# Macaron transformer block with ternary feed-forwards and causal rotary attention

A Trainium2 kernel in Tile, and a series of changes to it. Each change is traced through the code, then its result is given.

The kernel keeps 4096 tokens in eight SBUF blocks `xs[i]` and runs a feed-forward, sixteen causal attention sequences and a second feed-forward over them. A feed-forward step issues `up` for one of eight hidden chunks and `down` for the chunk two steps earlier, with activations split into a `high` and a `rest` part against ternary weights. Attention is cut into eight `slot` calls per sequence: `scores` fills PSUM, `weigh` writes the exponentials of one head pair into a `pT` tile, and `attend` multiplies four such tiles with `vals`, whose column of ones yields the softmax sums. The wrappers `tensor`, `vector`, `scalar`, `gpsimd` and `sync` keep each engine's instructions issued through them in the order of the code. Semaphores and slot releases are generated from the tile accesses, so a write to a reused slot waits for every accessor of the tile that held it.

## The reference

~~~python
import numpy as np
import jax
import jax.numpy as jnp
def _softmax(x, axis=-1):
    return jax.nn.softmax(x, axis=axis)
def _gelu(x):
    return jax.nn.gelu(x, approximate=True)
def _silu(x):
    return jax.nn.silu(x)
def _sigmoid(x):
    return jax.nn.sigmoid(x)
def _layernorm(x, axis=-1, eps=1e-05):
    m = jnp.mean(x, axis=axis, keepdims=True)
    v = jnp.var(x, axis=axis, keepdims=True)
    return (x - m) / jnp.sqrt(v + eps)
def _scatter_add(tgt, idx, src, axis=0):
    return tgt.at[idx].add(src)
def _segment_sum(src, seg, n):
    return jax.ops.segment_sum(src, seg, n)
kernel_name = 'mk_macaron_d1_jaxref_r8_b32a26'
def setup_inputs(seed: int=0):
    np.random.seed(seed)
    _w = jnp.asarray
    def _L0_attn_setup():
        import jax, jax.numpy as jnp
        import numpy as np
        D_MODEL = 256
        N_HEADS = 16
        HEAD_DIM = D_MODEL // N_HEADS
        ROPE_THETA = 10000.0
        BATCH = 2
        SEQ_LEN = 256
        def _apply_rope(x):
            S = x.shape[2]
            inv_freq = 1.0 / ROPE_THETA ** (jnp.arange(0, HEAD_DIM, 2, dtype=jnp.float32) / HEAD_DIM)
            t = jnp.arange(S, dtype=jnp.float32)
            freqs = jnp.outer(t, inv_freq)
            cos = jnp.cos(freqs)
            sin = jnp.sin(freqs)
            x1 = x[..., 0::2]
            x2 = x[..., 1::2]
            rot = jnp.stack([x1 * cos - x2 * sin, x1 * sin + x2 * cos], axis=-1)
            return rot.reshape(x.shape)
        key = jax.random.key(seed)
        ks = jax.random.split(key, 5)
        scale = 1.0 / np.sqrt(D_MODEL)
        x = jax.random.normal(ks[0], (BATCH, SEQ_LEN, D_MODEL), dtype=jnp.float32)
        Wq = jax.random.normal(ks[1], (D_MODEL, D_MODEL), dtype=jnp.float32) * scale
        Wk = jax.random.normal(ks[2], (D_MODEL, D_MODEL), dtype=jnp.float32) * scale
        Wv = jax.random.normal(ks[3], (D_MODEL, D_MODEL), dtype=jnp.float32) * scale
        Wo = jax.random.normal(ks[4], (D_MODEL, D_MODEL), dtype=jnp.float32) * scale
        return {'x': x, 'Wq': Wq, 'Wk': Wk, 'Wv': Wv, 'Wo': Wo}
    _L0_attn_in = _L0_attn_setup()
    def _L0_ffn_setup():
        import jax, jax.numpy as jnp
        import numpy as np
        EPS = 1e-08
        def _bit_quant(w):
            scale = jnp.maximum(jnp.mean(jnp.abs(w)), EPS)
            w_ternary = jnp.clip(jnp.round(w / scale), -1.0, 1.0)
            return w + jax.lax.stop_gradient(w_ternary - w)
        key = jax.random.key(seed)
        k = jax.random.split(key, 5)
        emb, dff = (256, 1024)
        B, S = (4, 256)
        x = jax.random.normal(k[0], (B, S, emb), dtype=jnp.float32)
        w1 = jax.random.normal(k[1], (dff, emb), dtype=jnp.float32) * 0.02
        b1 = jax.random.normal(k[2], (dff,), dtype=jnp.float32) * 0.02
        w2 = jax.random.normal(k[3], (emb, dff), dtype=jnp.float32) * 0.02
        b2 = jax.random.normal(k[4], (emb,), dtype=jnp.float32) * 0.02
        return {'x': x, 'w1': w1, 'b1': b1, 'w2': w2, 'b2': b2}
    _L0_ffn_in = _L0_ffn_setup()
    _d = {'L0_attn_x': _L0_attn_in['x'], 'L0_attn_Wq': _L0_attn_in['Wq'], 'L0_attn_Wk': _L0_attn_in['Wk'], 'L0_attn_Wv': _L0_attn_in['Wv'], 'L0_attn_Wo': _L0_attn_in['Wo'], 'L0_ffn_w1': _L0_ffn_in['w1'], 'L0_ffn_b1': _L0_ffn_in['b1'], 'L0_ffn_w2': _L0_ffn_in['w2'], 'L0_ffn_b2': _L0_ffn_in['b2']}
    _x0 = _d['L0_attn_x']
    _d['L0_attn_x'] = jax.random.normal(jax.random.fold_in(jax.random.key(seed), 1), (16, 256, 256), dtype=_x0.dtype)
    del _x0
    return _d
def reference(L0_attn_x, L0_attn_Wq, L0_attn_Wk, L0_attn_Wv, L0_attn_Wo, L0_ffn_w1, L0_ffn_b1, L0_ffn_w2, L0_ffn_b2):
    def _L0_attn_ref(x, Wq, Wk, Wv, Wo):
        import jax, jax.numpy as jnp
        import numpy as np
        D_MODEL = 256
        N_HEADS = 16
        HEAD_DIM = D_MODEL // N_HEADS
        ROPE_THETA = 10000.0
        BATCH = 2
        SEQ_LEN = 256
        def _apply_rope(x):
            S = x.shape[2]
            inv_freq = 1.0 / ROPE_THETA ** (jnp.arange(0, HEAD_DIM, 2, dtype=jnp.float32) / HEAD_DIM)
            t = jnp.arange(S, dtype=jnp.float32)
            freqs = jnp.outer(t, inv_freq)
            cos = jnp.cos(freqs)
            sin = jnp.sin(freqs)
            x1 = x[..., 0::2]
            x2 = x[..., 1::2]
            rot = jnp.stack([x1 * cos - x2 * sin, x1 * sin + x2 * cos], axis=-1)
            return rot.reshape(x.shape)
        B, S, _ = x.shape
        q = (x @ Wq.T).reshape(B, S, N_HEADS, HEAD_DIM).transpose(0, 2, 1, 3)
        k = (x @ Wk.T).reshape(B, S, N_HEADS, HEAD_DIM).transpose(0, 2, 1, 3)
        v = (x @ Wv.T).reshape(B, S, N_HEADS, HEAD_DIM).transpose(0, 2, 1, 3)
        q = _apply_rope(q)
        k = _apply_rope(k)
        scores = jnp.einsum('bhqd,bhkd->bhqk', q, k) / np.sqrt(HEAD_DIM).astype(np.float32)
        causal = jnp.tril(jnp.ones((S, S), dtype=bool))
        scores = jnp.where(causal, scores, -jnp.inf)
        attn = jax.nn.softmax(scores, axis=-1)
        out = jnp.einsum('bhqk,bhkd->bhqd', attn, v)
        out = out.transpose(0, 2, 1, 3).reshape(B, S, N_HEADS * HEAD_DIM)
        return out @ Wo.T
    def _L0_ffn_ref(x, w1, b1, w2, b2):
        import jax, jax.numpy as jnp
        import numpy as np
        EPS = 1e-08
        def _bit_quant(w):
            scale = jnp.maximum(jnp.mean(jnp.abs(w)), EPS)
            w_ternary = jnp.clip(jnp.round(w / scale), -1.0, 1.0)
            return w + jax.lax.stop_gradient(w_ternary - w)
        w1q = _bit_quant(w1)
        w2q = _bit_quant(w2)
        h = jnp.einsum('bsd,fd->bsf', x, w1q) + b1
        h = jax.nn.gelu(h, approximate=False)
        return jnp.einsum('bsf,df->bsd', h, w2q) + b2
    x = L0_attn_x
    x = x + 0.5 * _L0_ffn_ref(_layernorm(x, axis=-1), L0_ffn_w1, L0_ffn_b1, L0_ffn_w2, L0_ffn_b2)
    x = x + _L0_attn_ref(_layernorm(x, axis=-1), L0_attn_Wq, L0_attn_Wk, L0_attn_Wv, L0_attn_Wo)
    x = x + 0.5 * _L0_ffn_ref(_layernorm(x, axis=-1), L0_ffn_w1, L0_ffn_b1, L0_ffn_w2, L0_ffn_b2)
    return x
_drawn_inputs = setup_inputs
def setup_inputs(seed=0):
    import zlib
    import numpy as np
    out = dict(_drawn_inputs(seed))
    spreads = {}
    factors = {'L0_attn_Wq': 8.0,
     'L0_attn_Wk': 8.0,
     'L0_attn_Wv': 8.0,
     'L0_attn_Wo': 8.0,
     'L0_ffn_b1': 8.0,
     'L0_ffn_b2': 200.0}
    for name, (base, spread) in spreads.items():
        noise = np.random.default_rng([zlib.crc32(name.encode()), seed]).standard_normal(out[name].shape)
        drawn = base * np.exp(spread * noise) if base else spread * noise
        out[name] = jnp.asarray(drawn.astype(out[name].dtype))
    for name, factor in factors.items():
        out[name] = (out[name] * factor).astype(out[name].dtype)
    return out
~~~

## The kernel

This version passes the check below.

~~~python
from contextlib import ExitStack
import concourse.bass as bass
import concourse.tile as tile
from concourse import mybir
from concourse.masks import make_causal_mask, make_identity
from concourse._compat import with_exitstack
FP = mybir.dt.float32
FR = mybir.dt.float32r
AF = mybir.ActivationFunctionType
ALU = mybir.AluOpType
AX = mybir.AxisListType
PSUM = bass.MemoryType.PSUM
P = 128
D = 256
KC = D // P
FF = 1024
NFC = FF // P
H = 16
HD = D // H
S = 256
LN_EPS = 1e-5
QUANT_EPS = 1e-8
MASKED = -1e30
@with_exitstack
def kernel_body(
    ctx: ExitStack,
    tc: tile.TileContext,
    x: bass.AP,
    wqkvT: bass.AP,
    woT: bass.AP,
    w1T: bass.AP,
    b1T: bass.AP,
    w2T: bass.AP,
    b2: bass.AP,
    rope_c: bass.AP,
    rope_s: bass.AP,
    out: bass.AP,
):
    nc = tc.nc
    NT = x.shape[0]
    NB = NT // S
    NTILE = NT // P
    BT = 4
    TB = BT * P
    NBLK = NT // TB
    const = ctx.enter_context(tc.tile_pool(name="const", bufs=1))
    state = ctx.enter_context(tc.tile_pool(name="state", bufs=1))
    small = ctx.enter_context(tc.tile_pool(name="small", bufs=4))
    fp = ctx.enter_context(tc.tile_pool(name="ffn", bufs=2))
    pp = ctx.enter_context(tc.tile_pool(name="proj", bufs=2))
    hp = ctx.enter_context(tc.tile_pool(name="heads", bufs=2))
    prp = ctx.enter_context(tc.tile_pool(name="probs", bufs=5))
    ps_w = ctx.enter_context(tc.tile_pool(name="ps_w", bufs=2, space=PSUM))
    ps_m = ctx.enter_context(tc.tile_pool(name="ps_m", bufs=2, space=PSUM))
    ps_mm = ctx.enter_context(tc.tile_pool(name="ps_mm", bufs=2, space=PSUM))
    w1q = const.tile([P, KC, FF], FR, name="w1q")
    w2q = const.tile([P, NFC, D], FR, name="w2q")
    wqk = const.tile([P, KC, 2, 2, 4, 2, HD], FP, name="wqk")
    wv = const.tile([P, KC, D], FP, name="wv")
    wo = const.tile([P, KC, D], FP, name="wo")
    b1_sb = const.tile([P, NFC], FP, name="b1_sb")
    b2_sb = const.tile([P, D], FP, name="b2_sb")
    cos_sb = const.tile([P, 2, HD], FP, name="cos_sb")
    sin_sb = const.tile([P, 2, HD], FP, name="sin_sb")
    xs = [state.tile([P, BT, D], FP, name=f"x_{i}") for i in range(NBLK)]
    flat1, flat2 = (state.tile([P, 2 * FF], FP, name=f"w_{n}") for n in range(2))
    w1 = flat1.rearrange("p (k f) -> p k f", k=KC)
    w2 = flat2.rearrange("p (k d) -> p k d", k=NFC)
    def load_x(i, t0=0, t1=BT, queue=nc.sync):
        rows = slice(i * TB + t0 * P, i * TB + t1 * P)
        queue.dma_start(
            out=xs[i][:, t0:t1, :], in_=x[rows, :].rearrange("(n p) d -> p n d", p=P)
        )
    for t, queue in ((0, nc.sync), (2, nc.scalar)):
        load_x(0, t, t + 2, queue)
    for k, queue in enumerate((nc.sync, nc.scalar)):
        queue.dma_start(out=w1[:, k, :], in_=w1T[k * P : (k + 1) * P, :])
    nc.sync.dma_start(out=b1_sb, in_=b1T)
    nc.sync.dma_start(out=w2, in_=w2T.rearrange("(k p) d -> p k d", p=P))
    nc.sync.dma_start(out=b2_sb, in_=b2.to_broadcast([P, D]))
    for i in range(1, NBLK):
        load_x(i)
    for k in range(KC):
        rows = slice(k * P, (k + 1) * P)
        nc.sync.dma_start(out=wv[:, k, :], in_=wqkvT[rows, 2 * D :])
        for at in range(0, 2 * D, 4 * HD):
            n, j, e = at // D, at // P % 2, at // (4 * HD) % 2
            nc.sync.dma_start(
                out=wqk[:, k, n, j, :, e, :],
                in_=wqkvT[rows, at : at + 4 * HD].rearrange("p (r d) -> p r d", d=HD),
            )
    nc.sync.dma_start(out=wo, in_=woT.rearrange("(k p) f -> p k f", p=P))
    nc.sync.dma_start(out=cos_sb, in_=rope_c.rearrange("(c p) d -> p c d", p=P))
    nc.sync.dma_start(out=sin_sb, in_=rope_s.rearrange("(c p) d -> p c d", p=P))
    ident = const.tile([P, P], FP, name="ident")
    make_identity(nc, ident)
    averaging = const.tile([P, P], FP, name="averaging")
    nc.gpsimd.memset(averaging, 1.0 / (D * FF))
    mask_q = const.tile([P, S], FP, name="mask_q")
    nc.gpsimd.memset(mask_q[:, 0:P], 0.0)
    make_causal_mask(nc, mask_q[:, P:S], mask_val=MASKED)
    mask_k = const.tile([P, P], FP, name="mask_k")
    nc.gpsimd.memset(mask_k, 0.0)
    nc.gpsimd.affine_select(
        out=mask_k,
        in_=mask_k,
        compare_op=ALU.is_ge,
        fill=MASKED,
        base=0,
        pattern=[[1, P]],
        channel_multiplier=-1,
    )
    power = const.tile([P, BT], FP, name="power")
    nc.gpsimd.memset(power, -0.5)
    warm = const.tile([P, 1], FP, name="warm")
    nc.scalar.activation(warm, power[:, 0:1], AF.Gelu)
    vals = [state.tile([P, 2, H, 32], FP, name=f"vals_{i}") for i in range(2)]
    for v in vals:
        nc.gpsimd.memset(v, 0.0)
        nc.gpsimd.memset(v[:, :, :, HD : HD + 1], 1.0)
    maxes = [state.tile([P, 2, 2, P], FP, name=f"maxes_{i}") for i in range(2)]
    for v in maxes:
        nc.gpsimd.memset(v, 0.0)
    mv = [state.tile([P, NTILE, 2], FP, name=f"mv_{i}") for i in range(3)]
    rstd = [state.tile([P, NTILE], FP, name=f"rstd_{i}") for i in range(3)]
    class InOrder:
        def __init__(self, engine):
            self.engine = engine
        def __getattr__(self, name):
            def traced(*args, **kwargs):
                return tc.keep_in_program_order(getattr(self.engine, name)(*args, **kwargs))
            return traced
    tensor, vector, scalar, gpsimd, sync = (
        InOrder(engine) for engine in (nc.tensor, nc.vector, nc.scalar, nc.gpsimd, nc.sync)
    )
    def tokens(n):
        return xs[n // BT][:, n % BT, :]
    def stats(ln, n):
        st = small.tile([P, 6], FP, name="st")
        vector.bn_stats(st, tokens(n))
        vector.bn_aggr(mv[ln][:, n, :], st)
    def finish_stats(ln, first, n):
        var = small.tile([P, BT], FP, name="var")
        gpsimd.tensor_scalar(
            var[:, 0:n], mv[ln][:, first : first + n, 1], LN_EPS, 1.0, ALU.add, ALU.mult
        )
        gpsimd.tensor_tensor(
            rstd[ln][:, first : first + n], var[:, 0:n], power[:, 0:n], ALU.pow
        )
    def normalize(ln, n, to, engine=None):
        (engine or vector).tensor_scalar(
            to,
            tokens(n),
            mv[ln][:, n, 0:1],
            rstd[ln][:, n : n + 1],
            ALU.subtract,
            ALU.mult,
        )
    half = [small.tile([P, 2], FP, name=f"half_{n}", bufs=1) for n in range(2)]
    totals = [small.tile([P, 2], FP, name=f"totals_{n}", bufs=1) for n in range(2)]
    def sizes(n):
        for k in range(2):
            part = (flat1, flat2)[n][:, k * FF : (k + 1) * FF]
            total = totals[n][:, k : k + 1]
            if n == 0:
                vector.tensor_reduce(total, part, AX.X, ALU.add, apply_absolute_value=True)
            else:
                size = w2q[:, k * NFC // 2 : (k + 1) * NFC // 2, :]
                scalar.activation(
                    size.rearrange("p k d -> p (k d)"), part, AF.Abs, accum_out=total
                )
    def threshold(n):
        mean = ps_mm.tile([P, 1], FP, name="mm")
        for k in range(2):
            total = totals[n][:, k : k + 1]
            tensor.matmul(mean, averaging, total, start=(k == 0), stop=(k == 1))
        for k, factor in enumerate((0.5, -0.5)):
            vector.tensor_scalar(
                half[n][:, k : k + 1], mean, QUANT_EPS, factor, ALU.max, ALU.mult
            )
    def signs(n, of):
        w, to = of((w1, w2)[n]), of((w1q, w2q)[n])
        vector.tensor_scalar(to, w, half[n][:, 1:2], None, ALU.is_lt)
        vector.scalar_tensor_tensor(
            to, w, half[n][:, 0:1], to.bitcast(FP), ALU.is_gt, ALU.subtract
        )
    cosT = const.tile([P, S], FP, name="cosT")
    sinT = const.tile([P, S], FP, name="sinT")
    own = [const.tile([P, 1], FP, name=f"own_{e}") for e in range(2)]
    one = [const.tile([P, 1], FP, name=f"one_{e}") for e in range(2)]
    def make_tables():
        tp = ps_mm.tile([P, 2, S], FP, name="mm")
        for n, table in enumerate((cos_sb, sin_sb)):
            wide = small.tile([P, 2, P // HD, HD], FP, name="wide", bufs=2)
            gpsimd.tensor_copy(wide, table.unsqueeze(2).to_broadcast([P, 2, P // HD, HD]))
            for c in range(2):
                tensor.transpose(
                    tp[:, n, c * P : (c + 1) * P],
                    wide[:, c, :, :].rearrange("p h d -> p (h d)"),
                    ident,
                )
        scalar.copy(cosT, tp[:, 0, :])
        scalar.copy(sinT, tp[:, 1, :])
        columns = ident.rearrange("p (r e d) -> p r e d", e=2, d=HD)
        for e in range(2):
            vector.tensor_reduce(own[e], columns[:, :, e, :], AX.XY, ALU.add)
            vector.tensor_reduce(one[e], columns[:, :, 1 - e, 0:1], AX.XY, ALU.add)
    LATE = 2
    def ffn(ln, after):
        xn, xnT, hT, ys = {}, {}, {}, {}
        def measure(i):
            if ln == 0:
                for t in range(BT):
                    stats(0, i * BT + t)
                finish_stats(0, i * BT, BT)
        def prepare(i, engine=None):
            xn[i] = fp.tile([P, BT, D], FP, name="xn", bufs=1)
            for t in range(BT):
                normalize(ln, i * BT + t, xn[i][:, t, :], engine)
            xnT[i] = [fp.tile([P, KC, TB], FR, name=f"xnT_{n}") for n in range(2)]
        def add_bias(i):
            gpsimd.tensor_add(xs[i], xs[i], b2_sb.unsqueeze(1).to_broadcast([P, BT, D]))
        def turn_in(i, k):
            tp = ps_mm.tile([P, TB], FP, name="mm")
            for t in range(BT):
                tensor.transpose(
                    tp[:, t * P : (t + 1) * P], xn[i][:, t, k * P : (k + 1) * P], ident
                )
            high, rest = (xnT[i][n][:, k, :] for n in range(2))
            scalar.copy(high, tp)
            return lambda: vector.tensor_sub(rest, tp, high.bitcast(FP))
        def up(i, f):
            h = ps_m.tile([P, TB], FP, name="m")
            for n in range(2):
                for k in range(KC):
                    tensor.matmul(
                        h,
                        w1q[:, k, f * P : (f + 1) * P],
                        xnT[i][n][:, k, :],
                        start=(n == 0 and k == 0),
                        stop=(n == 1 and k == KC - 1),
                    )
            high = fp.tile([P, TB], FR, name="h_high", bufs=LATE + 3)
            rest = fp.tile([P, TB], FR, name="h_rest", bufs=LATE + 3)
            whole = fp.tile([P, TB], FP, name="h_whole", bufs=3)
            scalar.activation(high, h, AF.Gelu, bias=b1_sb[:, f : f + 1])
            scalar.activation(whole, h, AF.Gelu, bias=b1_sb[:, f : f + 1])
            engine = gpsimd if f in (1, 3, 5) and not (ln == 0 and i >= NBLK - 2) else vector
            engine.tensor_sub(rest, whole, high.bitcast(FP))
            hT[i, f] = (high, rest)
        def down(i, f):
            if f == 0 and ln == 2 and i == NBLK - 1:
                ys[i] = [ps_mm.tile([P, 2, D], FP, name="mm") for t in range(0, BT, 2)]
            elif f == 0:
                y = ps_w.tile([P, BT, D], FP, name="w")
                ys[i] = [y[:, t : t + 2, :] for t in range(0, BT, 2)]
            parts = hT.pop((i, f))
            order = [(t, n) for t in range(BT) for n in range(2)]
            if ln == 2 and (i, f) == (NBLK - 1, NFC - 1):
                order = [(t, n) for n in range(2) for t in range(BT)]
            for t, n in order:
                tensor.matmul(
                    ys[i][t // 2][:, t % 2, :],
                    parts[n][:, t * P : (t + 1) * P],
                    w2q[:, f, :],
                    start=(f == 0 and n == 0 and t % 2 == 0),
                    stop=(f == NFC - 1 and n == 1 and t % 2 == 1),
                )
            if f == NFC - 1:
                for t in range(0, BT, 2):
                    xt = xs[i][:, t : t + 2, :]
                    vector.scalar_tensor_tensor(
                        xt, ys[i][t // 2], 0.5, xt, ALU.mult, ALU.add
                    )
                for t in range(0, BT, 2):
                    after(i, t)
        def begin():
            measure(0)
            if ln == 0:
                sizes(0)
            prepare(0)
            if ln == 0:
                threshold(0)
                signs(0, lambda w: w[:, :, 0 : FF // 2])
            for k in range(KC):
                turn_in(0, k)()
            if ln == 0:
                signs(0, lambda w: w[:, :, FF // 2 :])
                sizes(1)
        def step(u):
            i, f = divmod(u, NFC)
            if i < NBLK:
                up(i, f)
                if ln == 0 and u == 0:
                    threshold(1)
                if ln == 0 and u in (0, 3):
                    part = slice(0, NFC // 2) if u == 0 else slice(NFC // 2, NFC)
                    signs(1, lambda w: w[:, part, :])
                if ln == 0 and u == 4:
                    gpsimd.tensor_scalar(b2_sb, b2_sb, 0.5, 0.0, ALU.mult, ALU.add)
                if u == 1:
                    measure(1)
                if ln == 0 and f >= 4 and i + 2 < NBLK:
                    stats(0, (i + 2) * BT + f - 4)
                    if f == NFC - 1:
                        finish_stats(0, (i + 2) * BT, BT)
                if i + 1 < NBLK:
                    if f == 3:
                        prepare(i + 1)
                    if f in (5, 6):
                        turn_in(i + 1, f - 5)()
                if f == (0 if ln == 0 and i >= NBLK - 2 else 1 if ln == 2 and i == NBLK - 1 else 6):
                    add_bias(i)
            if u >= LATE:
                down(*divmod(u - LATE, NFC))
            if ln == 0 and u == 2 * NFC + 2:
                make_tables()
            if ln == 0 and u < (NBLK - 1) * NFC and later:
                later.pop(0)()
        return begin, step, prepare, turn_in
    FFN_STEPS = NBLK * NFC + LATE
    later = []
    def after_first(i, t):
        todo = [lambda n=n: stats(1, i * BT + t + n) for n in range(2)]
        if t == BT - 2:
            todo.append(lambda: finish_stats(1, i * BT, BT))
        later.extend(todo)
    xn_a, xnT, qT, kT, o, oT, y_a = {}, {}, {}, {}, {}, {}, {}
    pT, sums = {}, {}
    raw, pair = (
        [flat1[:, at : at + 2 * S].rearrange("p (n s) -> p n s", n=2) for at in range(k, k + 4 * S, 2 * S)]
        for k in (0, 4 * S)
    )
    qk = [flat2[:, at : at + 2 * S].rearrange("p (n s) -> p n s", n=2) for at in (0, 2 * S)]
    def ready_x(b, engine=gpsimd):
        xn_a[b] = pp.tile([P, 2, D], FP, name="xn_a", bufs=1)
        for c in range(2):
            normalize(1, 2 * b + c, xn_a[b][:, c, :], engine)
    def turn_x(b):
        tp = ps_mm.tile([P, KC, S], FP, name="mm")
        for k in range(KC):
            for c in range(2):
                tensor.transpose(
                    tp[:, k, c * P : (c + 1) * P], xn_a[b][:, c, k * P : (k + 1) * P], ident
                )
        xnT[b] = pp.tile([P, KC, S], FP, name="xnT_a", bufs=3)
        scalar.copy(xnT[b], tp)
    def project_qk(b, j):
        to = ps_mm.tile([P, 2, S], FP, name="mm")
        for n in range(2):
            for k in range(KC):
                tensor.matmul(
                    to[:, n, :],
                    wqk[:, k, n, j].rearrange("p r e d -> p (r e d)"),
                    xnT[b][:, k, :],
                    start=(k == 0),
                    stop=(k == KC - 1),
                )
        scalar.copy(raw[j], to)
        for n in range(2):
            sync.dma_start(out=pair[j][n::2], in_=raw[j][1 - n :: 2])
    def rotate(b, j, part):
        if part == 0:
            gpsimd.tensor_mul(qk[j], raw[j], cosT.unsqueeze(1).to_broadcast([P, 2, S]))
            return
        gpsimd.tensor_mul(pair[j], pair[j], sinT.unsqueeze(1).to_broadcast([P, 2, S]))
        gpsimd.tensor_add(qk[j], qk[j], pair[j])
    def spread(b, j, e):
        if (j, e) == (0, 0):
            qT[b] = hp.tile([P, 4, S], FP, name="qT", bufs=3)
            kT[b] = hp.tile([P, 4, S], FP, name="kT", bufs=3)
        g = 2 * j + e
        scalar.activation(qT[b][:, g, :], qk[j][:, 0, :], AF.Identity, scale=own[e])
        scalar.activation(
            kT[b][:, g, :], qk[j][:, 1, :], AF.Identity, bias=one[e], scale=own[e]
        )
    def project_v(b, c):
        v = ps_mm.tile([P, D], FP, name="mm")
        for k in range(KC):
            tensor.matmul(
                v,
                xnT[b][:, k, c * P : (c + 1) * P],
                wv[:, k, :],
                start=(k == 0),
                stop=(k == KC - 1),
            )
        scalar.copy(vals[b % 2][:, c, :, 0:HD], v.rearrange("p (h d) -> p h d", d=HD))
    def turn_max(b, j):
        tp = ps_mm.tile([P, S], FP, name="mm")
        for c in range(2):
            tensor.transpose(tp[:, c * P : (c + 1) * P], maxes[b % 2][:, c, j, :], ident)
        mT = hp.tile([P, S], FP, name="mT")
        scalar.copy(mT, tp)
        for e in range(2):
            rows = slice(HD * (1 - e), P, 32)
            sync.dma_start(out=qT[b][rows, 2 * j + e, :], in_=mT[rows, :])
    def scores(bw, pw, bm, pm):
        w = m = None
        if bw is not None:
            w = ps_w.tile([P, 2, 512], FP, name="w")
        if bm is not None and bw is None:
            both = ps_w.tile([P, 2, 512], FP, name="w")
            m = [both[:, j, :] for j in range(2)]
        elif bm is not None:
            m = [ps_m.tile([P, 512], FP, name="m") for j in range(2)]
        for c in range(2):
            for j in range(2):
                if w is not None:
                    h = 2 * pw + j
                    rows, g = slice(32 * (h % 4), 32 * (h % 4) + 32), h // 4
                    tensor.matmul(
                        w[:, j, c * S : S + c * P],
                        kT[bw][rows, g, c * P : (c + 1) * P],
                        qT[bw][rows, g, c * P : S],
                        start=(c == 0),
                        stop=(c == 1),
                    )
                if m is not None:
                    h = 2 * pm + j
                    rows, g = slice(32 * (h % 4), 32 * (h % 4) + 32), h // 4
                    tensor.matmul(
                        m[j][:, c * P : c * P + (c + 1) * P],
                        qT[bm][rows, g, c * P : (c + 1) * P],
                        kT[bm][rows, g, 0 : (c + 1) * P],
                        start=(c == 0),
                        stop=(c == 1),
                    )
        if m is not None:
            for j in range(2):
                h = 2 * pm + j
                at = 32 * (h % 4) + HD * (1 - h // 4 % 2)
                for c in range(2):
                    cols = (c + 1) * P
                    vector.tensor_tensor_reduce(
                        out=pp.tile([P, S], FP, name="masked")[:, 0:cols],
                        in0=m[j][:, c * P : c * P + cols],
                        in1=mask_q[:, S - cols : S],
                        scale=-1.0,
                        scalar=-MASKED,
                        op0=ALU.add,
                        op1=ALU.min,
                        accum_out=maxes[bm % 2][:, c, h // 8, at : at + 1],
                    )
        def weigh():
            at = w.rearrange("p h (d w) -> p h d w", w=2 * P)[:, :, :, 0:P]
            mask = mask_k.unsqueeze(1).unsqueeze(1).to_broadcast([P, 2, 2, P])
            vector.tensor_add(at, at, mask)
            pT[bw, pw] = prp.tile([P, 2, S + P], FP, name="pT")
            scalar.activation(pT[bw, pw], w[:, :, 0 : S + P], AF.Exp, scale=HD**-0.5)
        return weigh if w is not None else lambda: None
    def attend(b, half):
        av = ps_mm.tile([P, 2, S], FP, name="mm")
        for n in range(2):
            g = 2 * half + n
            for c in range(2):
                for r in range(4):
                    tensor.matmul(
                        av[32 * r : 32 * r + 32, n, c * P : S],
                        vals[b % 2][:, c, 4 * g + r, :],
                        pT[b, 2 * g + r // 2][:, r % 2, c * S : S + c * P],
                        start=(c == 0),
                        stop=(c == 1),
                    )
        sums[b, half] = pp.tile([P, 2, S], FP, name="avs")
        scalar.copy(sums[b, half], av)
    def divide(b, half):
        if half == 0:
            o[b] = pp.tile([P, 2, H, HD], FP, name="o")
        tp = ps_mm.tile([P, 2, 8, 32], FP, name="mm")
        for c in range(2):
            for n in range(2):
                tensor.transpose(
                    tp[:, c, 4 * n : 4 * n + 4, :].rearrange("p h d -> p (h d)"),
                    sums[b, half][:, n, c * P : (c + 1) * P],
                    ident,
                )
        inv = pp.tile([P, 2, 8, 1], FP, name="inv")
        vector.reciprocal(inv, tp[:, :, :, HD : HD + 1])
        vector.tensor_mul(
            o[b][:, :, 8 * half : 8 * half + 8, :],
            tp[:, :, :, 0:HD],
            inv.to_broadcast([P, 2, 8, HD]),
        )
    def turn_out(b):
        tp = ps_mm.tile([P, KC, S], FP, name="mm")
        for k in range(KC):
            for c in range(2):
                tensor.transpose(
                    tp[:, k, c * P : (c + 1) * P],
                    o[b][:, c, 8 * k : 8 * k + 8, :].rearrange("p h d -> p (h d)"),
                    ident,
                )
        oT[b] = pp.tile([P, KC, S], FP, name="oT")
        scalar.copy(oT[b], tp)
    def project_out(b):
        y = y_a[b] = ps_mm.tile([P, 2, D], FP, name="mm")
        for c in range(2):
            for k in range(KC):
                tensor.matmul(
                    y[:, c, :],
                    oT[b][:, k, c * P : (c + 1) * P],
                    wo[:, k, :],
                    start=(k == 0),
                    stop=(k == KC - 1),
                )
    def add_out(b):
        at = 2 * b % BT
        xt = xs[2 * b // BT][:, at : at + 2, :]
        vector.tensor_add(xt, y_a[b], xt)
    def last_stats(b):
        for c in range(2):
            stats(2, 2 * b + c)
        finish_stats(2, 2 * b, 2)
    VALUES = {0: (8, 10), 1: (5, 7), NB - 1: (1, 3)}
    def slot(b, p, more=lambda: None):
        bw, bm = (n if 0 <= n < NB else None for n in (b - 1, b))
        up, now, past, last = (n if 0 <= n < NB else None for n in (b + 1, b, b - 1, b - 2))
        if p == 0 and 0 <= b - 3 < NB:
            add_out(b - 3)
        weigh = scores(bw, p, bm, p ^ 1)
        if p == 0 and last is not None:
            attend(last, 1)
        if p == 1 and past is not None:
            turn_max(past, 1)
        if p == 5:
            if now is not None:
                turn_max(now, 0)
            if last is not None:
                turn_out(last)
        for n, at in ((past, p + 8), (now, p)):
            slots = VALUES.get(n, (2, 6))
            if n is not None and at in slots:
                project_v(n, slots.index(at))
        if p in (1, 3) and up is not None:
            project_qk(up, p // 2)
        if p in (2, 3, 4, 5) and up is not None:
            rotate(up, p // 2 - 1, p % 2)
        if p == 4 and past is not None:
            attend(past, 0)
        if p == 6 and b + 2 < NB:
            turn_x(b + 2)
        if p == 7:
            if last is not None:
                project_out(last)
            if b + 3 < NB:
                ready_x(b + 3)
            if up is not None:
                spread(up, 0, 0)
        more()
        weigh()
        if p == 2 and last is not None:
            divide(last, 1)
        if p == 5 and past is not None:
            divide(past, 0)
        if p == 0 and 0 <= b - 3 < NB:
            last_stats(b - 3)
        for n, at in ((up, {7: (0, 1)}), (now, {2: (1, 0), 3: (1, 1)})):
            if n is not None and p in at:
                spread(n, *at[p])
        if b >= 1 and p % 2 == 1 and later:
            later.pop(0)()
    head = [
        lambda: (turn_x(0), ready_x(1, vector)),
        lambda: project_qk(0, 0),
        lambda: (rotate(0, 0, 0), project_qk(0, 1)),
        lambda: (turn_x(1), rotate(0, 0, 1), rotate(0, 1, 0), ready_x(2, vector)),
        lambda: rotate(0, 1, 1),
        lambda: (spread(0, 0, 0), spread(0, 0, 1)),
    ] + [lambda p=p: slot(0, p) for p in range(8)]
    begin, step, *_ = ffn(0, after_first)
    begin()
    for u in range(FFN_STEPS):
        step(u)
        if u == (NBLK - 3) * NFC + 6:
            ready_x(0, vector)
        if u >= FFN_STEPS - len(head):
            head[u - (FFN_STEPS - len(head))]()
    for b in range(1, NB - 1):
        for p in range(8):
            slot(b, p)
    def store(i, t):
        parts = [(t, 2, nc.sync)]
        if (i, t) == (NBLK - 1, BT - 2):
            parts = [(t, 1, nc.sync), (t + 1, 1, nc.scalar)]
        for at, n, queue in parts:
            rows = slice(i * TB + at * P, i * TB + (at + n) * P)
            queue.dma_start(
                out=out[rows, :].rearrange("(n p) d -> p n d", p=P), in_=xs[i][:, at : at + n, :]
            )
    begin, step, prepare, turn_in = ffn(2, store)
    rest = []
    for p in range(8):
        made = []
        slot(NB - 1, p, lambda: made.append(turn_in(0, p - 5)) if p in (5, 6) else None)
        for do in rest:
            do()
        rest = made
        if p == 0:
            prepare(0, gpsimd)
    a, z = NB - 2, NB - 1
    add_out(NB - 3)
    ahead = {
        0: lambda: (turn_max(z, 1), attend(a, 1)),
        4: lambda: turn_out(a),
        5: lambda: attend(z, 0),
        6: lambda: project_out(a),
    }
    behind = {
        2: lambda: (divide(a, 1), last_stats(NB - 3)),
        7: lambda: (add_out(a), last_stats(a), divide(z, 0)),
    }
    for p in range(8):
        weigh = scores(z, p, None, None)
        ahead.get(p, lambda: None)()
        weigh()
        behind.get(p, lambda: None)()
    tail = [
        lambda: attend(z, 1),
        lambda: divide(z, 1),
        lambda: turn_out(z),
        lambda: project_out(z),
        lambda: (add_out(z), last_stats(z)),
    ]
    for u in range(FFN_STEPS):
        step(u)
        if u < len(tail):
            tail[u]()
def _rope_tables():
    import numpy as np
    inv_freq = (
        1.0 / np.float32(10000.0) ** (np.arange(0, HD, 2, dtype=np.float32) / np.float32(HD))
    ).astype(np.float32)
    freqs = np.outer(np.arange(S, dtype=np.float32), inv_freq).astype(np.float32)
    cos, sin = np.cos(freqs), np.sin(freqs)
    c = np.stack([cos, cos], axis=-1).reshape(S, HD)
    s = np.stack([-sin, sin], axis=-1).reshape(S, HD)
    return np.ascontiguousarray(c, np.float32), np.ascontiguousarray(s, np.float32)
def kernel(**inputs):
    import numpy as np
    import concourse.bacc as bacc
    from concourse.bass_utils import run_bass_kernel_spmd
    a = {name: np.asarray(v) for name, v in inputs.items()}
    x = a["L0_attn_x"]
    rope_c, rope_s = _rope_tables()
    arrays = {
        "x": x.reshape(-1, D),
        "wqkvT": np.concatenate(
            [a["L0_attn_Wq"].T, a["L0_attn_Wk"].T, a["L0_attn_Wv"].T], axis=1
        ),
        "woT": a["L0_attn_Wo"].T,
        "w1T": a["L0_ffn_w1"].T,
        "b1T": a["L0_ffn_b1"].reshape(NFC, P).T,
        "w2T": a["L0_ffn_w2"].T,
        "b2": a["L0_ffn_b2"].reshape(1, D),
        "rope_c": rope_c,
        "rope_s": rope_s,
    }
    arrays = {f"in_{name}_dram": np.ascontiguousarray(v) for name, v in arrays.items()}
    nc = bacc.Bacc("TRN2", target_bir_lowering=False, num_devices=1)
    args = [
        nc.dram_tensor(name, v.shape, mybir.dt.from_np(v.dtype), kind="ExternalInput").ap()
        for name, v in arrays.items()
    ]
    args.append(nc.dram_tensor("out_0_dram", (x.shape[0] * S, D), FP, kind="ExternalOutput").ap())
    with tile.TileContext(nc) as tc:
        kernel_body(tc, *args)
    r = run_bass_kernel_spmd(nc, [arrays], core_ids=[0])
    return r.results[0]["out_0_dram"].reshape(x.shape)
~~~

## The check

Each version is built for the chip and then run in the instruction-level simulator with its race detector on. The run must end, and the outputs must be finite and agree with the reference within bounds. A version can fail by a data race (a PSUM bank conflict among them), a semaphore race, a deadlock, NaN or inf, wrong values, a read of memory that it has not written, or a refusal by the build. The simulator fills memory that was never written with NaN and refuses most reads of bytes that still belong to an earlier tile. Tile gives a tile its slot at its first write; tiles of one tag take their slots in the order in which the code first writes them, while other ready work may be reordered; a deadlock over slots is found when the kernel is built.

## Change 1, to the kernel above

~~~diff
--- before.py
+++ after.py
@@ -49,7 +49,7 @@
     fp = ctx.enter_context(tc.tile_pool(name="ffn", bufs=2))
     pp = ctx.enter_context(tc.tile_pool(name="proj", bufs=2))
     hp = ctx.enter_context(tc.tile_pool(name="heads", bufs=2))
-    prp = ctx.enter_context(tc.tile_pool(name="probs", bufs=5))
+    prp = ctx.enter_context(tc.tile_pool(name="probs", bufs=7))
     ps_w = ctx.enter_context(tc.tile_pool(name="ps_w", bufs=2, space=PSUM))
     ps_m = ctx.enter_context(tc.tile_pool(name="ps_m", bufs=2, space=PSUM))
     ps_mm = ctx.enter_context(tc.tile_pool(name="ps_mm", bufs=2, space=PSUM))
~~~

The change raises `bufs` of the `probs` pool from five to seven, so seven `pT` tiles can be live at once. Two things are to be checked: whether all SBUF pools together still fit in a partition with two more `pT` slots, and whether each `pT` slot is handed on only after the `attend` that reads its earlier tile.

`probs` serves one tag, `pT`, whose tile `[P, 2, S + P]` takes 2 × 384 × 4 bytes, or 3 KiB per partition, so `bufs=7` asks for 21 KiB. The pools opened before it, with small tiles rounded up to 32 bytes, take 30.0 KiB (`const`), 61.1 (`state`), 2.4 (`small`), 46.0 (`ffn`), 22.1 (`proj`) and 26.0 (`heads`), together 187.6 KiB. The Trainium skill's page "SBUF — State Buffer" gives 208 KiB of a trn2 partition as usable after the DMA-descriptor scratch. That leaves at most 20.4 KiB, which is less than 21.

In `slot`, `attend(past, 0)` at `p == 4` reads pairs 0 to 3, and `attend(last, 1)` at `p == 0` reads pairs 4 to 7, each traced before that call's `weigh()`. A slot is released only after every accessor of its tile, so the hand-over holds with seven slots.

The space does not hold. `probs` is the last SBUF pool opened, so the shortage falls on it and the kernel cannot be built.

Verdict: the build refuses it.

Result: the version was refused by the build.

~~~text
ValueError: Not enough space for pool "probs" with 21 kb per partition, max_allocated=0 in MemoryType.SB. There was 20.25 kb per partition left
  Pool allocated at kernel.py:52
  line 666, in kernel: kernel_body(tc, *args)
~~~

## Change 2, to the kernel above

~~~diff
--- before.py
+++ after.py
@@ -116,8 +116,7 @@
     nc.scalar.activation(warm, power[:, 0:1], AF.Gelu)
     vals = [state.tile([P, 2, H, 32], FP, name=f"vals_{i}") for i in range(2)]
     for v in vals:
-        nc.gpsimd.memset(v, 0.0)
-        nc.gpsimd.memset(v[:, :, :, HD : HD + 1], 1.0)
+        nc.gpsimd.memset(v, 1.0)
     maxes = [state.tile([P, 2, 2, P], FP, name=f"maxes_{i}") for i in range(2)]
     for v in maxes:
         nc.gpsimd.memset(v, 0.0)
@@ -245,7 +244,7 @@
             whole = fp.tile([P, TB], FP, name="h_whole", bufs=3)
             scalar.activation(high, h, AF.Gelu, bias=b1_sb[:, f : f + 1])
             scalar.activation(whole, h, AF.Gelu, bias=b1_sb[:, f : f + 1])
-            engine = gpsimd if f in (1, 3, 5) and not (ln == 0 and i >= NBLK - 2) else vector
+            engine = gpsimd if f in (1, 3, 5) and not (ln == 0 and i == NBLK - 1) else vector
             engine.tensor_sub(rest, whole, high.bitcast(FP))
             hT[i, f] = (high, rest)
         def down(i, f):
~~~

The change fills the `vals` tiles wholly with 1.0 and lets `gpsimd` compute `h_rest` for three chunks of block `NBLK - 2` in the first feed-forward. Two things are to be checked: whether columns of `vals` past `HD` reach no value that `divide` reads, and whether the `gpsimd` subtractions fit among that engine's in-order work without a circular wait.

`project_v` overwrites columns 0 to 15 of every head in `vals`, so after the single memset columns 16 to 31 hold 1.0. In `attend` they give output rows 16 to 31 of each group of 32, all equal to the finite sum of the probabilities. From `tp`, `divide` reads only `tp[:, :, :, HD : HD + 1]`, still that sum, and `tp[:, :, :, 0:HD]`. Columns 17 to 31 meet only zeros of `ident` in the values read.

`NBLK` is 8, so the moved subtractions belong to block 6, at steps 49, 51 and 53. They read `whole` and `high`, SBUF tiles written by the two `scalar.activation` lines just above. `h_rest` has `LATE + 3` = 5 slots: the tile of step u needs that of u - 5 released, whose reader `down` is traced in step u - 3.

Neighbouring `gpsimd` work, `add_bias(6)` at step 48, `finish_stats` in step 53 and `rotate(0, 0, 0)` at step 54, waits only for lines traced before it. Every wait points backwards, so no circle forms.

Verdict: it passes the check.

Result: the version passed the check.

## Change 3, to the kernel above

~~~diff
--- before.py
+++ after.py
@@ -49,7 +49,7 @@
     fp = ctx.enter_context(tc.tile_pool(name="ffn", bufs=2))
     pp = ctx.enter_context(tc.tile_pool(name="proj", bufs=2))
     hp = ctx.enter_context(tc.tile_pool(name="heads", bufs=2))
-    prp = ctx.enter_context(tc.tile_pool(name="probs", bufs=5))
+    prp = ctx.enter_context(tc.tile_pool(name="probs", bufs=6))
     ps_w = ctx.enter_context(tc.tile_pool(name="ps_w", bufs=2, space=PSUM))
     ps_m = ctx.enter_context(tc.tile_pool(name="ps_m", bufs=2, space=PSUM))
     ps_mm = ctx.enter_context(tc.tile_pool(name="ps_mm", bufs=2, space=PSUM))
~~~

The change raises `bufs` of the `probs` pool from five to six, giving `pT` one more slot. Two things are to be checked: whether the SBUF pools together still fit in a partition with the added `pT` slot, and whether `attend` still reads each `pT` tile before its slot passes to a later `weigh`.

A `pT` tile is `[P, 2, S + P]` in fp32, 3 KiB per partition, so six slots take 18 KiB. The other SBUF pools take 30.0 KiB (`const`), 61.1 (`state`), 2.4 (`small`), 46.0 (`ffn`), 22.1 (`proj`) and 26.0 (`heads`), together 187.6 KiB. The Trainium skill's page "SBUF — State Buffer" gives 208 KiB usable on trn2, which leaves about 20.4 KiB. The pool fits with more than 2 KiB over.

With six slots a `weigh` needs the tile written six before it to be released. Pairs 0 to 3 of a sequence follow pairs 2 to 5 of the one before, pairs 4 and 5 follow its pairs 6 and 7, and pairs 6 and 7 follow their own pairs 0 and 1.

In `slot` the readers are `attend(past, 0)` at `p == 4` and `attend(last, 1)` at `p == 0`, traced before `weigh()`. In the last loop they are `attend(a, 1)` in `ahead[0]` and `attend(z, 0)` in `ahead[5]`, again before `weigh()`. Each tile's reader therefore precedes the write that reuses its slot.

Verdict: it passes the check.

Result: the version passed the check.

## Change 4, on top of change 3

~~~diff
--- before.py
+++ after.py
@@ -162,7 +162,7 @@
         for k in range(2):
             part = (flat1, flat2)[n][:, k * FF : (k + 1) * FF]
             total = totals[n][:, k : k + 1]
-            if n == 0:
+            if n == 0 and k == 0:
                 vector.tensor_reduce(total, part, AX.X, ALU.add, apply_absolute_value=True)
             else:
                 size = w2q[:, k * NFC // 2 : (k + 1) * NFC // 2, :]
@@ -229,8 +229,9 @@
             high, rest = (xnT[i][n][:, k, :] for n in range(2))
             scalar.copy(high, tp)
             return lambda: vector.tensor_sub(rest, tp, high.bitcast(FP))
-        def up(i, f):
-            h = ps_m.tile([P, TB], FP, name="m")
+        first = {}
+        def up_first(i, f, to=None):
+            h = first[i, f] = ps_m.tile([P, TB], FP, name="m") if to is None else to
             for n in range(2):
                 for k in range(KC):
                     tensor.matmul(
@@ -240,12 +241,16 @@
                         start=(n == 0 and k == 0),
                         stop=(n == 1 and k == KC - 1),
                     )
+        def up(i, f):
+            if (i, f) not in first:
+                up_first(i, f)
+            h = first.pop((i, f))
             high = fp.tile([P, TB], FR, name="h_high", bufs=LATE + 3)
             rest = fp.tile([P, TB], FR, name="h_rest", bufs=LATE + 3)
             whole = fp.tile([P, TB], FP, name="h_whole", bufs=3)
             scalar.activation(high, h, AF.Gelu, bias=b1_sb[:, f : f + 1])
             scalar.activation(whole, h, AF.Gelu, bias=b1_sb[:, f : f + 1])
-            engine = gpsimd if f in (1, 3, 5) and not (ln == 0 and i >= NBLK - 2) else vector
+            engine = gpsimd if f in (1, 3, 5) and not (ln == 0 and i == NBLK - 1) else vector
             engine.tensor_sub(rest, whole, high.bitcast(FP))
             hT[i, f] = (high, rest)
         def down(i, f):
@@ -317,7 +322,7 @@
                 make_tables()
             if ln == 0 and u < (NBLK - 1) * NFC and later:
                 later.pop(0)()
-        return begin, step, prepare, turn_in
+        return begin, step, prepare, turn_in, up_first
     FFN_STEPS = NBLK * NFC + LATE
     later = []
     def after_first(i, t):
@@ -359,12 +364,13 @@
         scalar.copy(raw[j], to)
         for n in range(2):
             sync.dma_start(out=pair[j][n::2], in_=raw[j][1 - n :: 2])
-    def rotate(b, j, part):
-        if part == 0:
+    def rotate(b, j, *parts):
+        if 0 in parts:
             gpsimd.tensor_mul(qk[j], raw[j], cosT.unsqueeze(1).to_broadcast([P, 2, S]))
-            return
-        gpsimd.tensor_mul(pair[j], pair[j], sinT.unsqueeze(1).to_broadcast([P, 2, S]))
-        gpsimd.tensor_add(qk[j], qk[j], pair[j])
+        if 1 in parts:
+            gpsimd.tensor_mul(pair[j], pair[j], sinT.unsqueeze(1).to_broadcast([P, 2, S]))
+        if 2 in parts:
+            gpsimd.tensor_add(qk[j], qk[j], pair[j])
     def spread(b, j, e):
         if (j, e) == (0, 0):
             qT[b] = hp.tile([P, 4, S], FP, name="qT", bufs=3)
@@ -534,13 +540,13 @@
         if p in (1, 3) and up is not None:
             project_qk(up, p // 2)
         if p in (2, 3, 4, 5) and up is not None:
-            rotate(up, p // 2 - 1, p % 2)
+            rotate(up, p // 2 - 1, *((1, 2) if p % 2 else (0,)))
         if p == 4 and past is not None:
             attend(past, 0)
         if p == 6 and b + 2 < NB:
             turn_x(b + 2)
         if p == 7:
-            if last is not None:
+            if last is not None and b < NB - 1:
                 project_out(last)
             if b + 3 < NB:
                 ready_x(b + 3)
@@ -559,22 +565,31 @@
                 spread(n, *at[p])
         if b >= 1 and p % 2 == 1 and later:
             later.pop(0)()
-    head = [
-        lambda: (turn_x(0), ready_x(1, vector)),
-        lambda: project_qk(0, 0),
-        lambda: (rotate(0, 0, 0), project_qk(0, 1)),
-        lambda: (turn_x(1), rotate(0, 0, 1), rotate(0, 1, 0), ready_x(2, vector)),
-        lambda: rotate(0, 1, 1),
-        lambda: (spread(0, 0, 0), spread(0, 0, 1)),
-    ] + [lambda p=p: slot(0, p) for p in range(8)]
+    head = {
+        38: lambda: ready_x(0, vector),
+        40: lambda: turn_x(0),
+        41: lambda: ready_x(1, vector),
+        42: lambda: project_qk(0, 0),
+        44: lambda: rotate(0, 0, 0),
+        45: lambda: turn_x(1),
+        46: lambda: project_qk(0, 1),
+        47: lambda: rotate(0, 0, 1),
+        48: lambda: rotate(0, 0, 2),
+        50: lambda: (rotate(0, 1, 0), spread(0, 0, 0)),
+        52: lambda: (rotate(0, 1, 1), spread(0, 0, 1)),
+        55: lambda: rotate(0, 1, 2),
+        56: lambda: ready_x(2, vector),
+    }
+    HEAD = 59
     begin, step, *_ = ffn(0, after_first)
     begin()
     for u in range(FFN_STEPS):
         step(u)
-        if u == (NBLK - 3) * NFC + 6:
-            ready_x(0, vector)
-        if u >= FFN_STEPS - len(head):
-            head[u - (FFN_STEPS - len(head))]()
+        head.get(u, lambda: None)()
+        if u >= HEAD:
+            slot(0, u - HEAD)
+    for p in range(FFN_STEPS - HEAD, 8):
+        slot(0, p)
     for b in range(1, NB - 1):
         for p in range(8):
             slot(b, p)
@@ -587,7 +602,7 @@
             queue.dma_start(
                 out=out[rows, :].rearrange("(n p) d -> p n d", p=P), in_=xs[i][:, at : at + n, :]
             )
-    begin, step, prepare, turn_in = ffn(2, store)
+    begin, step, prepare, turn_in, up_first = ffn(2, store)
     rest = []
     for p in range(8):
         made = []
@@ -598,24 +613,31 @@
         if p == 0:
             prepare(0, gpsimd)
     a, z = NB - 2, NB - 1
-    add_out(NB - 3)
     ahead = {
-        0: lambda: (turn_max(z, 1), attend(a, 1)),
-        4: lambda: turn_out(a),
-        5: lambda: attend(z, 0),
-        6: lambda: project_out(a),
+        0: lambda: project_out(NB - 3),
+        1: lambda: turn_max(z, 1),
     }
     behind = {
-        2: lambda: (divide(a, 1), last_stats(NB - 3)),
-        7: lambda: (add_out(a), last_stats(a), divide(z, 0)),
+        0: lambda: add_out(NB - 3),
+        1: lambda: prepare(1, gpsimd),
+        2: lambda: attend(a, 1),
+        3: lambda: up_first(0, 0),
+        4: lambda: (divide(a, 1), last_stats(NB - 3)),
+        5: lambda: (up_first(0, 1), turn_out(a)),
+        6: lambda: (turn_in(1, 0)(), attend(z, 0)),
+        7: lambda: (turn_in(1, 1)(), project_out(a), add_out(a), divide(z, 0), last_stats(a)),
     }
     for p in range(8):
         weigh = scores(z, p, None, None)
         ahead.get(p, lambda: None)()
         weigh()
         behind.get(p, lambda: None)()
+    more = ps_w.tile([P, 2, TB], FP, name="w")
+    for f in range(2):
+        up_first(0, 2 + f, more[:, f, :])
     tail = [
         lambda: attend(z, 1),
+        lambda: None,
         lambda: divide(z, 1),
         lambda: turn_out(z),
         lambda: project_out(z),
~~~

The change splits `up` so matmuls can be issued early through `up_first`, reschedules the head and the last attention sequences, and adds `prepare(1, gpsimd)`. Two things are to be checked: whether six `pT` slots and two `ps_mm` slots let `attend(z, 0)` run after `turn_out(a)` and `turn_in(1, 0)`, and whether the second `prepare(1)` inside `step` gets `xnT` slots and yields the same values.

`attend(a, 1)` now follows `weigh()` at `p` = 2, so pairs 4 to 7 of `a` and pairs 0 and 1 of `z` fill six `pT` slots. The `weigh` of pair 2 waits on `scalar`, while `tensor` runs on to `attend(a, 1)`, whose `ps_mm` slot `add_out(NB - 3)` has freed. Four `pT` slots come free, and pairs 2 to 5 take them. Pair 6 then needs `attend(z, 0)`. Before it, `turn_out(a)` and `turn_in(1, 0)` take the two `ps_mm` slots, but `scalar.copy(oT[b], tp)` is traced at `p` = 5, ahead of pair 6. It frees one slot, `attend(z, 0)` takes it, and pairs 0 to 3 are released.

`xnT_0` and `xnT_1` have two slots each: block 0 holds one, the first `xnT[1]` the other. That first pair's last accessor is `vector.tensor_sub` in `turn_in`, traced at `p` = 6 and 7, so its slots are free when `turn_in` writes the second pair in steps 5 and 6. `xs[1]` and the entries of block 1 in `mv[2]` and `rstd[2]` are unchanged until `add_bias(1)` at step 14. The values are the same and complete before `up(1, 0)` at step 8. In `head`, `rotate(0, 0, 2)` at step 48 precedes `spread(0, 0, 0)` at step 50, and `rotate(0, 1, 2)` at step 55 precedes the spreads of `qk[1]` in `slot(0, 2)` and `slot(0, 3)`.

Verdict: it passes the check.

Result: the version passed the check.

## Change 5, on top of change 4

~~~diff
--- before.py
+++ after.py
@@ -49,7 +49,7 @@
     fp = ctx.enter_context(tc.tile_pool(name="ffn", bufs=2))
     pp = ctx.enter_context(tc.tile_pool(name="proj", bufs=2))
     hp = ctx.enter_context(tc.tile_pool(name="heads", bufs=2))
-    prp = ctx.enter_context(tc.tile_pool(name="probs", bufs=6))
+    prp = ctx.enter_context(tc.tile_pool(name="probs", bufs=5))
     ps_w = ctx.enter_context(tc.tile_pool(name="ps_w", bufs=2, space=PSUM))
     ps_m = ctx.enter_context(tc.tile_pool(name="ps_m", bufs=2, space=PSUM))
     ps_mm = ctx.enter_context(tc.tile_pool(name="ps_mm", bufs=2, space=PSUM))
@@ -309,12 +309,12 @@
                     stats(0, (i + 2) * BT + f - 4)
                     if f == NFC - 1:
                         finish_stats(0, (i + 2) * BT, BT)
-                if i + 1 < NBLK:
+                if i + 1 < NBLK and (ln, i) != (2, 0):
                     if f == 3:
                         prepare(i + 1)
                     if f in (5, 6):
                         turn_in(i + 1, f - 5)()
-                if f == (0 if ln == 0 and i >= NBLK - 2 else 1 if ln == 2 and i == NBLK - 1 else 6):
+                if f == (1 if i == NBLK - 1 else 6):
                     add_bias(i)
             if u >= LATE:
                 down(*divmod(u - LATE, NFC))
~~~

The change returns `probs` to five slots, skips `step`'s preparation of block 1 in the second feed-forward, and moves some `add_bias` calls. Two things are to be checked: whether `xnT[1]` is complete before `up(1, 0)` without that preparation, and whether `attend(z, 0)` can get a `ps_mm` slot while `weigh`, `turn_out(a)` and `turn_in(1, 0)` wait on five `pT` slots.

`prepare(1, gpsimd)` at `p` = 1 of the last loop creates `xn[1]` and `xnT[1]`. `turn_in(1, 0)` at `p` = 6 and `turn_in(1, 1)` at `p` = 7 write both halves of both tiles, and `up(1, 0)` is traced later, in step 8. Block 1 needs no second preparation.

Pairs 4 to 7 of `a` and pair 0 of `z` fill five `pT` slots. `tensor` reaches `attend(a, 1)`, which frees four, and pairs 1 to 4 of `z` take them. Pairs 0 to 4 now hold all five, and in-order `scalar` stops at the `weigh` of pair 5. Only `attend(z, 0)`, at `p` = 6, reads pairs 0 to 3.

`tensor` goes on: `turn_out(a)` takes one `ps_mm` slot and `turn_in(1, 0)` the other. Their readers `scalar.copy(oT[b], tp)` and `scalar.copy(high, tp)` are traced after the `weigh` of pairs 5 and 6, so neither slot is released. `attend(z, 0)` needs a third. The `weigh` of pair 5 waits for `attend(z, 0)`, that for the copy of `oT`, and the copy for the `weigh`: the circle is closed.

Verdict: it deadlocks.

Result: the version deadlocked.

~~~text
DeadlockException: Deadlock detected!
Tile pT_6861 (needed by I-6862, InstActivation from kernel.py::131) is waiting for a slot of tag 'pT' (without tag= or offset=, a tile's tag is its name) of pool 'probs' (bufs=5); all of that tag's slots are held by pT_6765, pT_6781, pT_6796, pT_6823, pT_6836.
Tile mm_6890 (needed by I-6891, InstMatmult from kernel.py::131) is waiting for a slot of tag 'mm' (without tag= or offset=, a tile's tag is its name) of pool 'ps_mm' (bufs=2); all of that tag's slots are held by mm_6868, mm_6883.
If the tiles on a line above must be live at the same time, raise bufs= for their tag or give some of them another tag.
  line 687, in kernel: with tile.TileContext(nc) as tc:
~~~

## Change 6, on top of change 4

~~~diff
--- before.py
+++ after.py
@@ -49,7 +49,7 @@
     fp = ctx.enter_context(tc.tile_pool(name="ffn", bufs=2))
     pp = ctx.enter_context(tc.tile_pool(name="proj", bufs=2))
     hp = ctx.enter_context(tc.tile_pool(name="heads", bufs=2))
-    prp = ctx.enter_context(tc.tile_pool(name="probs", bufs=6))
+    prp = ctx.enter_context(tc.tile_pool(name="probs", bufs=5))
     ps_w = ctx.enter_context(tc.tile_pool(name="ps_w", bufs=2, space=PSUM))
     ps_m = ctx.enter_context(tc.tile_pool(name="ps_m", bufs=2, space=PSUM))
     ps_mm = ctx.enter_context(tc.tile_pool(name="ps_mm", bufs=2, space=PSUM))
@@ -162,7 +162,7 @@
         for k in range(2):
             part = (flat1, flat2)[n][:, k * FF : (k + 1) * FF]
             total = totals[n][:, k : k + 1]
-            if n == 0 and k == 0:
+            if n == 0:
                 vector.tensor_reduce(total, part, AX.X, ALU.add, apply_absolute_value=True)
             else:
                 size = w2q[:, k * NFC // 2 : (k + 1) * NFC // 2, :]
@@ -230,8 +230,8 @@
             scalar.copy(high, tp)
             return lambda: vector.tensor_sub(rest, tp, high.bitcast(FP))
         first = {}
-        def up_first(i, f, to=None):
-            h = first[i, f] = ps_m.tile([P, TB], FP, name="m") if to is None else to
+        def up_first(i, f):
+            h = first[i, f] = ps_m.tile([P, TB], FP, name="m")
             for n in range(2):
                 for k in range(KC):
                     tensor.matmul(
@@ -309,12 +309,12 @@
                     stats(0, (i + 2) * BT + f - 4)
                     if f == NFC - 1:
                         finish_stats(0, (i + 2) * BT, BT)
-                if i + 1 < NBLK:
+                if i + 1 < NBLK and (ln, i) != (2, 0):
                     if f == 3:
                         prepare(i + 1)
                     if f in (5, 6):
                         turn_in(i + 1, f - 5)()
-                if f == (0 if ln == 0 and i >= NBLK - 2 else 1 if ln == 2 and i == NBLK - 1 else 6):
+                if f == (1 if i == NBLK - 1 else 6):
                     add_bias(i)
             if u >= LATE:
                 down(*divmod(u - LATE, NFC))
@@ -615,30 +615,25 @@
     a, z = NB - 2, NB - 1
     ahead = {
         0: lambda: project_out(NB - 3),
-        1: lambda: turn_max(z, 1),
+        3: lambda: up_first(0, 0),
     }
     behind = {
-        0: lambda: add_out(NB - 3),
-        1: lambda: prepare(1, gpsimd),
-        2: lambda: attend(a, 1),
-        3: lambda: up_first(0, 0),
-        4: lambda: (divide(a, 1), last_stats(NB - 3)),
-        5: lambda: (up_first(0, 1), turn_out(a)),
-        6: lambda: (turn_in(1, 0)(), attend(z, 0)),
-        7: lambda: (turn_in(1, 1)(), project_out(a), add_out(a), divide(z, 0), last_stats(a)),
+        0: lambda: (add_out(NB - 3), turn_max(z, 1), prepare(1, gpsimd)),
+        1: lambda: attend(a, 1),
+        3: lambda: (divide(a, 1), last_stats(NB - 3)),
+        4: lambda: (up_first(0, 1), turn_out(a)),
+        5: lambda: attend(z, 0),
+        6: lambda: project_out(a),
+        7: lambda: (add_out(a), divide(z, 0), last_stats(a)),
     }
     for p in range(8):
         weigh = scores(z, p, None, None)
         ahead.get(p, lambda: None)()
         weigh()
         behind.get(p, lambda: None)()
-    more = ps_w.tile([P, 2, TB], FP, name="w")
-    for f in range(2):
-        up_first(0, 2 + f, more[:, f, :])
     tail = [
-        lambda: attend(z, 1),
-        lambda: None,
-        lambda: divide(z, 1),
+        lambda: (turn_in(1, 0)(), attend(z, 1)),
+        lambda: (turn_in(1, 1)(), divide(z, 1)),
         lambda: turn_out(z),
         lambda: project_out(z),
         lambda: (add_out(z), last_stats(z)),
~~~

The change returns `probs` to five slots, drops the `ps_w` early matmuls and repeated block 1 preparation, and moves `attend`, `turn_out` and `turn_in` around the last scores loop. Two things are to be checked: whether `attend(z, 0)` can free `pT` slots for `weigh` with both `ps_mm` slots obtainable, and whether both `turn_in(1, k)` calls fill `xnT[1]` before `up(1, 0)` reads it.

Pairs 4 to 7 of `a` and pair 0 of `z` fill the five `pT` slots. `attend(a, 1)` at `p` = 1 finds a `ps_mm` slot, since `add_out(NB - 3)` and the copy of `mT` are traced before the `weigh` of pair 1. It frees four `pT` slots, which pairs 1 to 4 take, and `scalar` then waits at pair 5. The next `ps_mm` tiles are those of `divide(a, 1)`, released by `vector.tensor_mul` at `p` = 3, and of `turn_out(a)`, released by `scalar.copy(oT[b], tp)` at `p` = 4. Both releases precede the `weigh` of pair 5, so `attend(z, 0)` at `p` = 5 gets a slot on `tensor` and frees pairs 0 to 3.

`prepare(1, gpsimd)` at `p` = 0 creates `xnT[1]`, and the condition `(ln, i) != (2, 0)` keeps `step` from replacing it. `turn_in(1, 0)()` follows step 0 and `turn_in(1, 1)()` follows step 1; each call runs the copy of `high` and the returned subtraction into `rest`. All four parts are written before `up(1, 0)` reads them in step 8.

Verdict: it passes the check.

Result: the version passed the check.

## Change 7, on top of change 4

~~~diff
--- before.py
+++ after.py
@@ -49,7 +49,7 @@
     fp = ctx.enter_context(tc.tile_pool(name="ffn", bufs=2))
     pp = ctx.enter_context(tc.tile_pool(name="proj", bufs=2))
     hp = ctx.enter_context(tc.tile_pool(name="heads", bufs=2))
-    prp = ctx.enter_context(tc.tile_pool(name="probs", bufs=6))
+    prp = ctx.enter_context(tc.tile_pool(name="probs", bufs=7))
     ps_w = ctx.enter_context(tc.tile_pool(name="ps_w", bufs=2, space=PSUM))
     ps_m = ctx.enter_context(tc.tile_pool(name="ps_m", bufs=2, space=PSUM))
     ps_mm = ctx.enter_context(tc.tile_pool(name="ps_mm", bufs=2, space=PSUM))
@@ -309,12 +309,12 @@
                     stats(0, (i + 2) * BT + f - 4)
                     if f == NFC - 1:
                         finish_stats(0, (i + 2) * BT, BT)
-                if i + 1 < NBLK:
+                if i + 1 < NBLK and (ln, i) != (2, 0):
                     if f == 3:
                         prepare(i + 1)
                     if f in (5, 6):
                         turn_in(i + 1, f - 5)()
-                if f == (0 if ln == 0 and i >= NBLK - 2 else 1 if ln == 2 and i == NBLK - 1 else 6):
+                if f == (1 if i == NBLK - 1 else 6):
                     add_bias(i)
             if u >= LATE:
                 down(*divmod(u - LATE, NFC))
@@ -540,7 +540,7 @@
         if p in (1, 3) and up is not None:
             project_qk(up, p // 2)
         if p in (2, 3, 4, 5) and up is not None:
-            rotate(up, p // 2 - 1, *((1, 2) if p % 2 else (0,)))
+            rotate(up, p // 2 - 1, p % 2)
         if p == 4 and past is not None:
             attend(past, 0)
         if p == 6 and b + 2 < NB:
~~~

The change raises `probs` to seven slots, skips `step`'s preparation of block 1 in the second feed-forward, moves some `add_bias` calls, and passes `p % 2` to `rotate` in `slot`. Two things are to be checked: whether the SBUF pools fit in a partition with seven `pT` slots, and whether `slot` makes `rotate` run every part, including adding `pair[j]` into `qk[j]`, before `spread`.

A `pT` tile `[P, 2, S + P]` takes 3 KiB per partition, so seven slots ask for 21 KiB. The six SBUF pools opened before `probs` take 30.0 KiB (`const`), 61.1 (`state`), 2.4 (`small`), 46.0 (`ffn`), 22.1 (`proj`) and 26.0 (`heads`), together 187.6 KiB. The Trainium skill's page "SBUF — State Buffer" gives 208 KiB usable on trn2. At most 20.4 KiB is left, which does not hold 21 KiB, so `probs` cannot be placed.

In `rotate(b, j, *parts)`, part 0 multiplies `raw[j]` into `qk[j]`, part 1 scales `pair[j]`, and part 2 adds `pair[j]` into `qk[j]`. `slot` now passes only `p % 2`, so the calls at `p` = 2 to 5 run parts 0, 1, 0 and 1. `head` runs part 2 for sequence 0 alone; for sequences 1 to 15 `spread` copies values without the sine term, and their scores are wrong.

That is a second fault, but it shows only in computed outputs. Pool space is settled while the kernel is built, before the simulator runs, so the shortage in `probs` is met first.

Verdict: the build refuses it.

Result: the version was refused by the build.

~~~text
ValueError: Not enough space for pool "probs" with 21 kb per partition, max_allocated=0 in MemoryType.SB. There was 20.25 kb per partition left
  Pool allocated at kernel.py:52
  line 688, in kernel: kernel_body(tc, *args)
~~~
